# A change to a kernel

A Trainium2 kernel in raw Bass. Each change is traced through the code before it is run; then its result is given, and at the end why.

## The inputs

The reference program's inputs, by name, type and shape:

~~~text
x: float32 [16, 100, 256]
ctx_1024: float32 [16, 361, 256]
mask_Bx1x1xS2_ff1: float32 [16, 1, 1, 361]
L0_xattn_wq: float32 [256, 256]
L0_xattn_bq: float32 [256]
L0_xattn_wk: float32 [256, 256]
L0_xattn_bk: float32 [256]
L0_xattn_wv: float32 [256, 256]
L0_xattn_bv: float32 [256]
L0_xattn_wo: float32 [256, 256]
L0_xattn_bo: float32 [256]
L0_ffn_norm_g: float32 [256]
L0_ffn_norm_b: float32 [256]
L0_ffn_slot_g: float32 [256]
L0_ffn_slot_b: float32 [256]
L0_ffn_scale: float32 [1]
L0_ffn_slot_embeds: float32 [16, 64, 256]
L0_ffn_Wg: float32 [16, 256, 512]
L0_ffn_bg: float32 [16, 512]
L0_ffn_Wu: float32 [16, 256, 512]
L0_ffn_bu: float32 [16, 512]
L0_ffn_Wd: float32 [16, 512, 256]
L0_ffn_bd: float32 [16, 256]
~~~

## The kernel

This version passes the check below. Parts that the changes do not touch are left out, as marked.

~~~python
from contextlib import ExitStack
import concourse.bass as bass
from concourse import mybir
ALU = mybir.AluOpType
ACT = mybir.ActivationFunctionType
AX = mybir.AxisListType
F32 = mybir.dt.float32
F32R = mybir.dt.float32r
BF16 = mybir.dt.bfloat16
F16 = mybir.dt.float16
P = 128
BANK = 512
B, N, S, D = 16, 100, 361, 256
H = 16
HD = D // H
# ... lines 16 to 18 left out
E, SL, F = 16, 64, 512
# ... lines 20 to 22 left out
ROWS_B = ROWS_A + 2
KC, NKC = 121, 3
KLAST = S - KC * (NKC - 1)
HH = H // 2
HB = HH // 2
# ... lines 28 to 30 left out
NBUF = 3
SLOTS = 15
AT = {
    "rows": 0, "max": 0, "heads": 2, "maxT": 8, "max_parts": 9,
# ... lines 35 to 41 left out
V_GROUPS = [(0, 2), (2, 3)]
def kc_size(j):
    return KC if j < NKC - 1 else KLAST
def at(ap, b):
    v = ap[bass.ds(b, 1)]
    names = " ".join("abcd"[:len(v.shape) - 1])
    return v.rearrange(f"o {names} -> (o {names.split()[0]}) {' '.join(names.split()[1:])}")
def at_mid(t, b):
    return t[:, bass.ds(b, 1), :].rearrange("p o d -> p (o d)")
def v_part(t, r, j0, j1, kn):
    return t[0:kn, j0:j1, :, r * HD:(r + 1) * HD]
def v_heads(t, j0, j1, kn):
    return t[0:kn, j0:j1, :].rearrange("p j (h d) -> p j h d", d=HD)
def v_ps_heads(t, kn):
    return t[0:kn].rearrange("p j (h d) -> p j h d", d=HD)
SC = E * SL // P
# ... lines 58 to 63 stand in the diff
def bu_col(t, pair, e, c):
    return t[:, 1, bass.ds(2 * pair + e, 1), c]
SLOTS_RT = 6
AT_RT = {
    "lcopy": 0, "tokmax": 1, "e_comb": 2, "lT": (0, 2), "slotmax": (2, 4), "e_disp": (2, 2),
    "rz": 1, "rz_slot": 0, "combT": (0, 0), "combT_out": (0, 1), "dispT": (5, 5), "dispT_out": (5, 5),
    "xnT": 0, "xnT_out": 0, "logits": 4,
    "ln1": 0, "ln2": 3, "ln3": 4,
}
def attention_phase(nc, ctx, a, keep):
# ... lines 74 to 76 left out
    def sb(name, shape, dt):
        return ctx.enter_context(nc.sbuf_tensor(name, shape, dt))
    def sem(name):
        return ctx.enter_context(nc.semaphore(name))
    def banks(name):
        return [ctx.enter_context(nc.psum_tensor(f"{name}{i}", [P, BANK], F32)) for i in range(2)]
    proj, rows_ps, cols_ps, out_ps = banks("at_proj"), banks("at_rows"), banks("at_cols"), banks("at_out")
# ... lines 84 to 88 left out
    y_ps = proj[1][0:N, D:2 * D]
    v_ps = [proj[0][:, :].rearrange("p (j d) -> p j d", j=2), proj[1][:, D:2 * D].rearrange("p (j d) -> p j d", j=1)]
    o_ps = [t[0:N, 0:HH * OW].rearrange("p (h w) -> p h w", h=HH) for t in out_ps]
    w = {n: sb(f"w_{n}", [P, 2, D], F32) for n in ("q", "k", "v", "o")}
    bq, bk = sb("bq", [P, 2], F32), sb("bk", [P, 2], F32)
    bv, bo = sb("bv", [N, D], F32), sb("bo", [N, D], F32)
    mask_in, mask_f, mask_r = sb("mask_in", [B, S], F32), sb("mask_f", [B, S], F32), sb("mask_r", [B, S], F32)
    mask_p = sb("mask_p", [B, 3, S], BF16)
# ... lines 97 to 99 left out
    xl, xlT = sb("xl", [N, D], F32), sb("xlT", [P, 2, N], F32)
# ... lines 101 to 103 left out
    v_r = sb("v_r", [KC, NKC, D], F32)
# ... lines 105 to 111 left out
    att_n, att = sb("att_n", [N, H, HD], F32), sb("att", [N, D], F32)
    attT = sb("attT", [P, 2, N], F32)
    slot, seT = sb("slot", [P, SC, D], F32), keep["seT"]
    slot_g, slot_b, scale = sb("slot_g", [P, D], F32), sb("slot_b", [P, D], F32), sb("scale", [P, 1], F32)
    slot_st, slot_mv, slot_rs = sb("slot_st", [P, SC, 6], F32), sb("slot_mv", [P, SC, 2], F32), sb("slot_rs", [P, SC], F32)
    slot_ve = sb("slot_ve", [P, SC], F32)
    slot_in, slot_gain, slot_stats, slot_means, slot_var, slot_rstd, slot_norm, slot_scaled, slot_ready, seT_done, seT_ready = (
        sem(n) for n in ("slot_in", "slot_gain", "slot_stats", "slot_means", "slot_var", "slot_rstd", "slot_norm",
                         "slot_scaled", "slot_ready", "seT_done", "seT_ready"))
    kq_dram = [nc.dram_tensor(f"kq_parts{i}", [D, 3, S + N], BF16, kind="Internal").ap() for i in range(NBUF)]
    mask_dram = nc.dram_tensor("mask_parts", [B, 3, S], BF16, kind="Internal").ap()
    w_in = {n: sem(f"w{n}_in") for n in w}
    bias_in, vec_in, mask_ld = sem("qk_bias_in"), sem("vec_in"), sem("mask_ld")
    mask_step, mask_done, mask_stored = sem("mask_step"), sem("mask_done"), sem("mask_stored")
    rows_set, rows_set_pool, ones_set = sem("rows_set"), sem("rows_set_pool"), sem("ones_set")
    ctx_in, x_in, base_ready = [sem(f"ctx_in{i}") for i in range(3)], [sem(f"x_in{i}") for i in range(2)], sem("base_ready")
    ln_stats, ln_mv, ln_var, ln_rstd, xl_ready = sem("ln_stats"), sem("ln_mv"), sem("ln_var"), sem("ln_rstd"), sem("xl_ready")
    xlT_done, xlT_ready, q_done, k_done, v_done = sem("xlT_done"), sem("xlT_ready"), sem("q_done"), sem("k_done"), sem("v_done")
    k_f_ready, q_f_ready = sem("k_f_ready"), sem("q_f_ready")
    kq_hi, kq_res, kq_mid, kq_lo = sem("kq_hi"), sem("kq_res"), sem("kq_mid"), sem("kq_lo")
    parts_stored, kq_in = sem("parts_stored"), [sem(f"kq_in{i}") for i in range(NBUF)]
    v_hi, v_res, v_mid, v_lo = sem("v_hi"), sem("v_res"), sem("v_mid"), sem("v_lo")
    s_done, max_ready, maxT_done, max_hi, max_lo = sem("s_done"), sem("max_ready"), sem("maxT_done"), sem("max_hi"), sem("max_lo")
    maxrow_in = sem("maxrow_in")
    st_done, p_f_ready, p_hi, p_lo_dve, p_lo_pool, pv_done = (
        sem("st_done"), sem("p_f_ready"), sem("p_hi"), sem("p_lo_dve"), sem("p_lo_pool"), sem("pv_done"))
    osum_ready, rden_ready, attn_ready, att_ready = sem("osum_ready"), sem("rden_ready"), sem("attn_ready"), sem("att_ready")
    attT_done, attT_ready, y_done, x1_ready = sem("attT_done"), sem("attT_ready"), sem("y_done"), sem("x1_ready")
    def steps(eng, step):
        for t in range(-3, 3):
            step(t, t, 0)
        trips = (B - 7) // NBUF
# ... lines 144 to 146 left out
        for t in range(NBUF * trips + 3, B + 2):
            step(t, t, 0)
    def stages(t):
        return 0 <= t - 1 < B, 0 <= t < B, 0 <= t + 1 < B, 0 <= t + 2 < B, 0 <= t + 3 < B
# ... lines 151 to 164 left out
    waited = keep["waited"]
    block = ctx.enter_context(nc.Block())
    @block.sync
    def _(sp):
        def load_w(n):
            sp.dma_start(w[n][:], a["w" + n].rearrange("(c p) n -> p c n", p=P)).then_inc(w_in[n], 16)
        def load_ctx(n, par, done=ctx_in[2]):
            sp.dma_start(cx[par][:], at(ctxT, n).rearrange("(c p) k -> p c k", p=P)).then_inc(done, 16)
# ... lines 173 to 178 left out
        sp.dma_start(x_all[:, 4:B], x[4:B].rearrange("b n d -> n b d")).then_inc(x_in[1], 16)
# ... lines 180 to 182 left out
        def step(b, t, trip):
            out, weights, maxima, values, keys = stages(t)
            if maxima:
                m, i = b + 1, (t + 1) % NBUF
                sp.wait_ge(max_hi, m + 1)
                sp.wait_ge(max_lo, m + 1)
                for r in range(2):
                    sp.dma_start(kq[i][ROWS_A + r:ROWS_A + r + 1, :, S:S + N], max_p[:, r, :]).then_inc(maxrow_in, 16)
                if t + 4 < B:
                    sp.wait_ge(v_done, 2 * m + 2)
                    sp.sem_inc(waited, 1)
                    load_ctx(b + 4, (t + 4) % NBUF)
            if keys:
                p, i = b + 3, (t + 3) % NBUF
                if weights:
                    sp.wait_ge(st_done, NB * (b + 1))
                if t < 0:
                    if p < 2:
                        sp.wait_ge(rows_set, p + 1)
                    else:
                        sp.wait_ge(rows_set_pool, 1)
                sp.dma_start(kq[i][3 * 32:ROWS_A, :, 0:S],
                             at(mask_dram, p).rearrange("r (o k) -> r o k", o=1).broadcast_to([3, H, S])
                             ).then_inc(kq_in[i], 16)
                sp.wait_ge(kq_hi, p + 1)
                sp.wait_ge(kq_mid, p + 1)
                sp.wait_ge(kq_lo, p + 1)
                sp.dma_start(kq_dram[i].rearrange("(c p) r k -> p c r k", p=P), kq_p[:]).then_inc(parts_stored, 16)
                sp.wait_ge(parts_stored, 16 * p + 16)
                by_head = kq_dram[i].rearrange("(h d) r k -> d h r k", d=HD)
                for n, (kp, qp) in enumerate(PRODUCTS):
                    rows = slice(HD * n, HD * n + HD)
                    sp.dma_start(kq[i][rows, :, 0:S], by_head[:, :, kp, 0:S]).then_inc(kq_in[i], 16)
                    sp.dma_start(kq[i][rows, :, S:S + N], by_head[:, :, qp, S:S + N]).then_inc(kq_in[i], 16)
        steps(sp, step)
    @block.gpsimd
    def _(pool):
        def residual(lo, hi):
            nc.gpsimd.tensor_tensor(x1_all[:, lo:hi], x_all[:, lo:hi], bo[:].rearrange("p (o d) -> p o d", o=1).broadcast_to([N, hi - lo, D]),
                                    ALU.add).then_inc(base_ready, 1)
        def step(b, t, trip):
            out, weights, maxima, values, keys = stages(t)
            p, n, m = b + 3, b + 2, b + 1
            if keys:
# ... lines 227 to 229 left out
                pool.sem_inc(waited, 1)
                nc.gpsimd.tensor_scalar(var_eps[:], mv[:, 1:2], LN_EPS, None, ALU.add).then_inc(ln_var, 1)
# ... lines 232 to 235 left out
            if values:
                for g, (j0, j1) in enumerate(V_GROUPS):
# ... lines 238 to 251 left out
            if t == -2:
                pool.wait_ge(slot_means, SC)
                nc.gpsimd.tensor_scalar(slot_ve[:], slot_mv[:, :, 1], LN_EPS, None, ALU.add).then_inc(slot_var, 1)
# ... lines 255 to 265 left out
            gain, bias = (v[:].rearrange("p (o d) -> p o d", o=1).broadcast_to([P, SC, D]) for v in (slot_g, slot_b))
# ... lines 267 to 270 left out
            if t == B - 2:
                pool.wait_ge(slot_scaled, 1)
                nc.gpsimd.tensor_tensor(slot[:], slot[:], bias, ALU.add).then_inc(slot_ready, 1)
        steps(pool, step)
    @block.vector
    def _(dve):
# ... lines 277 to 279 left out
        nc.vector.tensor_scalar(mask_f[:], mask_in[:], -1.0, MASK_ADD * SCALE_INV, ALU.add, ALU.mult).then_inc(mask_step, 1)
# ... lines 281 to 301 left out
        def part(s, b, t, trip):
# ... lines 303 to 323 left out
            if s == AT["ln"] and keys:
# ... lines 325 to 329 left out
                dve.sem_inc(waited, 1)
# ... lines 331 to 338 left out
            if s == AT["sum"] and out:
# ... lines 340 to 342 left out
                for g in range(2):
                    hs = slice(HH * g, HH * g + HH)
                    nc.vector.tensor_reduce(o_sum[:, hs, :], o_ps[g][:, :, 0:3 * HD].rearrange("p h (r d) -> p h d r", r=3),
                                            AX.X, ALU.add).then_inc(osum_ready, 1)
# ... lines 347 to 379 left out
        def step(b, t, trip):
            for s in range(SLOTS):
                part(s + SLOTS, b - 1, t - 1, trip)
                part(s, b, t, trip)
            if t == -2:
                slot_embeddings()
        steps(dve, step)
    @block.scalar
    def _(act):
# ... lines 389 to 397 left out
        for t, n, rows in ((slot_g, "slot_g", P), (slot_b, "slot_b", P), (scale, "scale", P), (keep["norm_g"], "norm_g", N), (keep["norm_b"], "norm_b", N)):
            act.dma_start(t[:], a[n].partition_broadcast(rows)).then_inc(slot_in, 16)
        act.wait_ge(bias_in, 32)
        def part(s, b, t, trip):
# ... lines 402 to 421 left out
            if weights and u in range(NB):
                i, kn = u // 2, kc_size(u // 4)
                src = cols_ps[u % 2][0:kn, 0:HB * N].rearrange("p (h n) -> p h n", n=N)
                hs = slice(HB * (u % 2), HB * (u % 2) + HB)
# ... lines 426 to 464 left out
        def step(b, t, trip):
            for s in range(SLOTS):
                part(s + SLOTS, b - 1, t - 1, trip)
                part(s, b, t, trip)
            if t == B - 1:
                for g in range(SC // 2):
                    act.wait_ge(seT_done, g + 1)
                    nc.scalar.activation(seT[:, :, 2 * g * P:(2 * g + 2) * P], rows_ps[g % 2][:, :].rearrange("p (c s) -> p c s", c=2),
                                         ACT.Copy).then_inc(seT_ready, 1)
        steps(act, step)
    @block.tensor
    def _(pe):
        pe.wait_ge(keep["ident_set"], 2)
        pe.wait_ge(ones_set, NBUF)
        def part(s, b, t, trip):
# ... lines 480 to 492 left out
            def scores_t(u):
# ... lines 494 to 499 left out
                for e in range(HB):
                    h = (u % 4) * HB + e
                    mm = nc.tensor.matmul(cols_ps[u % 2][0:kn, e * N:e * N + N], kq[t % NBUF][0:ROWS_B, h, j * KC:j * KC + kn],
                                          kq[t % NBUF][0:ROWS_B, h, S:S + N], start=True, stop=True)
                mm.then_inc(st_done, 1)
            def weighted(i):
# ... lines 506 to 513 left out
                for e in range(HH):
                    h = (i % 2) * HH + e
                    for part, pt in enumerate((p_h, p_l)):
                        mm = nc.tensor.matmul(o_ps[i % 2][:, e, :], pt[i][0:kn, e, :], v3[t % NBUF][0:kn, j, h, :],
# ... lines 518 to 520 left out
            def keys_proj(c):
# ... lines 522 to 534 left out
                for kc in range(2):
                    mm = nc.tensor.matmul(k_ps[c], w["k"][:, kc, c * P:(c + 1) * P], cx_p[:, kc, :], start=(kc == 0), stop=(kc == 1))
                mm.then_inc(k_done, 1)
            def values_proj(j):
# ... lines 539 to 547 left out
                for kc in range(2):
                    mm = nc.tensor.matmul(v_ps[g][0:kn, j - V_GROUPS[g][0], :], cx_n[:, kc, j * KC:j * KC + kn], w["v"][:, kc, :],
# ... lines 550 to 557 left out
            if keys:
# ... lines 559 to 561 left out
                if s == AT["xlT"]:
                    pe.wait_ge(xl_ready, p + 1)
                    pe.wait_ge(k_f_ready, 2 * p + 1)
                    for c in range(2):
                        mm = nc.tensor.transpose(xlT_ps[:, c, :], xl[:, c * P:(c + 1) * P], ident[0:N, 0:N])
                    mm.then_inc(xlT_done, 1)
                if s == AT["q"]:
# ... lines 569 to 571 left out
                    for c in range(2):
                        for kc in range(2):
                            mm = nc.tensor.matmul(q_ps[:, c, :], w["q"][:, kc, c * P:(c + 1) * P], xlT[:, kc, :], start=(kc == 0), stop=(kc == 1))
                    mm.then_inc(q_done, 1)
            if out:
                if s == AT["attT"]:
# ... lines 578 to 583 left out
                    for c in range(2):
                        mm = nc.tensor.transpose(attT_ps[:, c, :], att[:, c * P:(c + 1) * P], ident[0:N, 0:N])
                    mm.then_inc(attT_done, 1)
                if s == AT["y"]:
# ... lines 588 to 590 left out
                    for kc in range(2):
                        mm = nc.tensor.matmul(y_ps, attT[:, kc, :], w["o"][:, kc, :], start=(kc == 0), stop=(kc == 1))
# ... lines 593 to 602 left out
        def step(b, t, trip):
            for s in range(SLOTS):
                part(s + SLOTS, b - 1, t - 1, trip)
                part(s, b, t, trip)
            if t == B - 1:
                pe.wait_ge(slot_ready, 1)
                pe.wait_ge(max_lo, B)
                for g in range(SC // 2):
                    if g >= 2:
                        pe.wait_ge(seT_ready, g - 1)
                    for c in range(2):
                        for j in range(2):
                            mm = nc.tensor.transpose(rows_ps[g % 2][:, (2 * c + j) * P:(2 * c + j + 1) * P], slot[:, 2 * g + j, c * P:(c + 1) * P], ident[:])
                    mm.then_inc(seT_done, 1)
        steps(pe, step)
def routing_phase(nc, ctx, a, keep):
    x1_all, xn_all, ident, neg_half, seT = keep["x1"], keep["xn"], keep["ident"], keep["neg_half"], keep["seT"]
    norm_g, norm_b = keep["norm_g"], keep["norm_b"]
    combine_dram, dispatch_dram = keep["combine_dram"], keep["dispatch_dram"]
    def sb(name, shape, dt):
        return ctx.enter_context(nc.sbuf_tensor(name, shape, dt))
    def sem(name):
        return ctx.enter_context(nc.semaphore(name))
    def psum(name, shape):
        return ctx.enter_context(nc.psum_tensor(name, shape, F32))
# ... lines 628 to 641 left out
    l1_stats, l1_mv, l1_ve, l1_rs, l1_ready = (sem("l1_" + n) for n in ("stats", "mv", "ve", "rs", "ready"))
    l2_stats, l2_mv, l2_ve, l2_rs, l2_n, l2_g, xn_ready = (sem("l2_" + n) for n in ("stats", "mv", "ve", "rs", "n", "g", "ready"))
    xn_kept, xnT_done, xnT_ready, logits_done = sem("xn_kept"), sem("xnT_done"), sem("xnT_ready"), sem("logits_done")
    tokmax_ready, ecomb_ready, lcopy_ready, rz_ready = (sem(n) for n in ("tokmax_ready", "ecomb_ready", "lcopy_ready", "rz_ready"))
    lT_done, slotmax_ready, edisp_ready, rzs_ready, dispn_ready = (
        sem(n) for n in ("lT_done", "slotmax_ready", "edisp_ready", "rzs_ready", "dispn_ready"))
    combT_done, combT_ready, comb_stored = sem("combT_done"), sem("combT_ready"), keep["comb_stored"]
    dispT_done, dispT_ready, disp_stored = sem("dispT_done"), sem("dispT_ready"), keep["disp_stored"]
# ... lines 650 to 658 left out
    waited = keep["waited"]
    block = ctx.enter_context(nc.Block())
    @block.sync
    def _(sp):
        def step(b, t):
            weights, exps, logit, norm = stages(t)
            if t == B - 2:
                sp.wait_ge(disp_stored, 16 * (B - 3))
                sp.dma_start(keep["disp"][:, 0:BH], dispatch_dram[0, :, 0:BH]).then_inc(keep["disp_first"][0], 16)
            if weights:
                sp.wait_ge(combT_ready, 2 * b)
                sp.dma_start(combine_dram[:, :, bass.ds(b - 1, 1), :].rearrange("j p o n -> p j (o n)"), combT[:]).then_inc(comb_stored, 16)
                sp.wait_ge(dispT_ready, 2 * b)
                sp.dma_start(dispatch_dram[:, :, bass.ds(b - 1, 1), :].rearrange("j n o s -> n j (o s)"),
                             dispT[:].rearrange("n (j s) -> n j s", j=SC)).then_inc(disp_stored, 16)
        steps(sp, step)
    @block.gpsimd
    def _(pool):
        def step(b, t):
            weights, exps, logit, norm = stages(t)
            p = b + 2
            if weights:
                pool.wait_ge(edisp_ready, SC * b)
                pool.wait_ge(rzs_ready, b)
                if t >= 2:
                    pool.wait_ge(dispT_done, 2 * (b - 1))
                nc.gpsimd.tensor_tensor(disp_n[:], e_disp[:], rz_slot[:].rearrange("p (j o) -> p j o", o=1).broadcast_to([P, SC, N]),
                                        ALU.mult).then_inc(dispn_ready, 1)
            if norm:
                pool.wait_ge(l1_mv, p + 1)
                pool.sem_inc(waited, 1)
                nc.gpsimd.tensor_scalar(ve[:], mv[:, 1:2], LN_EPS, None, ALU.add).then_inc(l1_ve, 1)
                pool.wait_ge(l1_ve, p + 1)
                if t >= -1:
                    pool.wait_ge(l1_ready, p)
                nc.gpsimd.tensor_tensor(rs[:], ve[:], neg_half[0:N, :], ALU.pow).then_inc(l1_rs, 1)
                pool.wait_ge(l2_mv, p + 1)
                pool.sem_inc(waited, 1)
                nc.gpsimd.tensor_scalar(ve2[:], mv2[:, 1:2], LN_EPS, None, ALU.add).then_inc(l2_ve, 1)
                pool.wait_ge(l2_ve, p + 1)
                if t >= -1:
                    pool.wait_ge(l2_n, p)
                nc.gpsimd.tensor_tensor(rs2[:], ve2[:], neg_half[0:N, :], ALU.pow).then_inc(l2_rs, 1)
            if t in (-1, 0):
                load_gate_up(pool, a, keep, t + 1, 0)
            if t == 1:
                load_hidden_bias(pool, a, keep)
                for e in range(2):
                    load_down(pool, a, keep, e, 0)
        steps(pool, step)
    @block.vector
    def _(dve):
        def part(s, b, t):
# ... lines 712 to 719 left out
            if weights and s == AT_RT["rz"]:
                dve.wait_ge(ecomb_ready, b)
                nc.vector.reciprocal(keep["rz"][:, bass.ds(b - 1, 1)], z_tok[:]).then_inc(rz_ready, 1)
# ... lines 723 to 739 left out
            if norm and s == AT_RT["ln1"]:
                nc.vector.bn_stats(st[:], at_mid(x1_all, p)).then_inc(l1_stats, 1)
                dve.wait_ge(l1_stats, p + 1)
                dve.sem_inc(waited, 1)
                nc.vector.bn_aggr(mv[:], st[:]).then_inc(l1_mv, 1)
            if norm and s == AT_RT["ln2"]:
# ... lines 746 to 750 left out
                dve.sem_inc(waited, 1)
                nc.vector.bn_aggr(mv2[:], st2[:]).then_inc(l2_mv, 1)
            if norm and s == AT_RT["ln3"]:
# ... lines 754 to 761 left out
                nc.vector.tensor_tensor(xn[:], y3[:], norm_b[:], ALU.add).then_inc(xn_ready, 1)
        def step(b, t):
            for s in range(SLOTS_RT):
                part(s + SLOTS_RT, b - 1, t - 1)
                part(s, b, t)
            if t in (1, B - 2):
                weights_lo(nc, dve, keep, 0 if t == 1 else 1, 0)
        steps(dve, step)
    @block.scalar
    def _(act):
        def part(s, b, t):
# ... lines 773 to 803 left out
            if logit and s == AT_RT["xnT_out"]:
                act.wait_ge(xn_ready, n + 1)
                act.sem_inc(waited, 1)
# ... lines 807 to 811 left out
        def step(b, t):
            for s in range(SLOTS_RT):
                part(s + SLOTS_RT, b - 1, t - 1)
                part(s, b, t)
            if t in (1, B - 2):
                weights_hi(nc, act, keep, 0 if t == 1 else 1, 0)
        steps(act, step)
    @block.tensor
    def _(pe):
        def part(s, b, t):
            weights, exps, logit, norm = stages(t)
            n = b + 1
            for g in range(2):
                if weights and s == AT_RT["combT"][g]:
# ... lines 826 to 828 left out
                    for j in range(SG):
                        s0 = (g * SG + j) * P
                        mm = nc.tensor.transpose(out_ps[:, g, j * N:(j + 1) * N], e_comb[:, s0:s0 + P], ident[0:N, 0:N])
                    mm.then_inc(combT_done, 1)
                if exps and s == AT_RT["lT"][g]:
# ... lines 834 to 836 left out
                    for j in range(SG):
                        s0 = (g * SG + j) * P
                        mm = nc.tensor.transpose(lT_ps[:, g, j * N:(j + 1) * N], l_sb[:, s0:s0 + P], ident[0:N, 0:N])
                    mm.then_inc(lT_done, 1)
                if weights and s == AT_RT["dispT"][g]:
                    pe.wait_ge(dispn_ready, b)
                    pe.wait_ge(combT_ready, 2 * (b - 1) + g + 1)
                    for j in range(SG):
                        mm = nc.tensor.transpose(out_ps[0:N, g, j * P:(j + 1) * P], disp_n[:, g * SG + j, :], ident[:])
                    mm.then_inc(dispT_done, 1)
            if logit and s == AT_RT["xnT"]:
# ... lines 848 to 850 left out
                for c in range(2):
                    mm = nc.tensor.transpose(xnT_ps[:, c, :], xn[:, c * P:(c + 1) * P], ident[0:N, 0:N])
                mm.then_inc(xnT_done, 1)
            if logit and s == AT_RT["logits"]:
# ... lines 855 to 857 left out
                for g in range(2):
                    for c in range(2):
                        mm = nc.tensor.matmul(logits[0:N, g, :], xnT[:, c, :], seT[:, c, g * BANK:(g + 1) * BANK], start=(c == 0), stop=(c == 1))
                mm.then_inc(logits_done, 1)
        def step(b, t):
            for s in range(SLOTS_RT):
                part(s + SLOTS_RT, b - 1, t - 1)
                part(s, b, t)
        steps(pe, step)
def expert_weights(nc, ctx):
    def sb(name, shape, dt):
        return ctx.enter_context(nc.sbuf_tensor(name, shape, dt))
    def sems(name):
        return [ctx.enter_context(nc.semaphore(f"{name}{e}")) for e in range(2)]
    return {
# ... lines 873 to 875 left out
        "wd": [sb(f"wd{e}", [P, FC, D], F32) for e in range(2)],
        "bd": [sb(f"bd{e}", [P, D], F32) for e in range(2)],
        "bgu": sb("bgu", [P, 2, E, FC], F32),
        "disp": sb("disp", [N, B, P], F32),
        "disp_first": sems("disp_first"), "disp_in": sems("disp_in"),
        "bias_in": ctx.enter_context(nc.semaphore("bias_in")),
# ... lines 882 to 884 left out
def load_gate_up(eng, a, keep, e, pair):
    for i, n in enumerate(("Wg", "Wu")):
        src = at(a[n].rearrange("e (c p) f -> e p c f", p=P), 2 * pair + e)
        eng.dma_start(keep["wgu"][e][:, :, i, :], src).then_inc(keep["wgu_in"][e], 16)
def load_down(eng, a, keep, e, pair):
    ex = 2 * pair + e
    eng.dma_start(keep["wd"][e][:], at(a["Wd"].rearrange("e (c p) d -> e p c d", p=P), ex)).then_inc(keep["wd_in"][e], 16)
# ... lines 892 to 902 left out
def expert_phase(nc, ctx, a, keep, out):
    acc, xn_all, rz = keep["x1"], keep["xn"], keep["rz"]
    combine_dram, dispatch_dram = keep["combine_dram"], keep["dispatch_dram"]
    def sb(name, shape, dt):
        return ctx.enter_context(nc.sbuf_tensor(name, shape, dt))
    def sem(name):
        return ctx.enter_context(nc.semaphore(name))
    def psum(name, shape):
        return ctx.enter_context(nc.psum_tensor(name, shape, F32))
    gate_ps = [psum(f"gate{i}", [P, ROWS]) for i in range(2)]
# ... lines 913 to 920 stand in the diff
    bias_in, wd_in, wl_ready = keep["bias_in"], keep["wd_in"], keep["wl_ready"]
    wdh_ready, wdl_ready = keep["wdh_ready"], keep["wdl_ready"]
    slot_h = [sb(f"slot_h{i}", [P, 2, 2, BH, SL], F32R) for i in range(2)]
# ... lines 924 to 939 stand in the diff
            step(pair, False, False)
        step(E // 2 - 1, False, True)
    waited = keep["waited"]
    block = ctx.enter_context(nc.Block())
    @block.sync
# ... lines 945 to 971 stand in the diff
                    pool.wait_ge(wl_ready[e], pair + 1)
                    pool.sem_inc(waited, 1)
                    load_gate_up(pool, a, keep, e, pair + 1)
                pool.wait_ge(slots_done, 4 * (2 * pair + 2))
                pool.sem_inc(waited, 1)
                for h in range(2):
                    hb = slice(BH * h, BH * h + BH)
                    pool.dma_start(disp[:, hb], at(dispatch_dram, pair + 1)[:, hb]).then_inc(disp_in[h], 16)
# ... lines 980 to 986 stand in the diff
                    pool.sem_inc(waited, 1)
# ... lines 988 to 1010 stand in the diff
            slots_lo(0, 0, r)
        def step(pair, first, last):
            for h in range(2):
                hs = 2 * pair + h
                nxt = not (last and h == 1)
                prev = not (first and h == 0)
                for e in range(2):
                    u = 2 * hs + e
                    for c in range(FC):
                        dve.wait_ge(up_done, FC * u + c + 1)
                        dve.wait_ge(gelu_ready, FC * u + c + 1)
                        nc.vector.scalar_tensor_tensor(gate[c % 2][:], up_ps[c % 2][:], bu_col(bgu, pair, e, c), gate[c % 2][:],
                                                       ALU.add, ALU.mult).then_inc(hid_ready, 1)
                        dve.wait_ge(hidh_ready, FC * u + c + 1)
                        if not (first and h == 0 and e == 0):
                            dve.wait_ge(down_done, 2 * u)
                        nc.vector.tensor_tensor(hid_l[:, c, :], gate[c % 2][:], hid_h[:, c, :].bitcast(F32), ALU.subtract).then_inc(hidl_ready, 1)
                        if h == 0 and c == 2:
                            dve.wait_ge(wdh_ready[e], pair + 1)
                            if not first:
                                dve.wait_ge(down_done, 2 * u - 2)
                            nc.vector.tensor_tensor(wd_l[e][:], wd[e][:], wd_h[e][:].bitcast(F32), ALU.subtract).then_inc(wdl_ready[e], 1)
                        r = 2 * e + c // 2
# ... lines 1034 to 1063 stand in the diff
        def step(pair, first, last):
            for h in range(2):
                hs = 2 * pair + h
                nxt = not (last and h == 1)
                for e in range(2):
                    u = 2 * hs + e
                    for c in range(FC):
                        act.wait_ge(gate_done, FC * u + c + 1)
                        if not (first and h == 0 and e == 0 and c < 2):
                            act.wait_ge(hidl_ready, FC * u + c - 1)
                        act.sem_inc(waited, 1)
                        nc.scalar.activation(gate[c % 2][:], gate_ps[c % 2][:], ACT.Gelu, bias=bg_col(bgu, pair, e, c)).then_inc(gelu_ready, 1)
                        act.wait_ge(hid_ready, FC * u + c + 1)
                        if not (first and h == 0 and e == 0):
                            act.wait_ge(down_done, 2 * u)
                        nc.scalar.activation(hid_h[:, c, :], gate[c % 2][:], ACT.Copy).then_inc(hidh_ready, 1)
                        if h == 0 and c == 1:
                            act.wait_ge(wd_in[e], 32 * pair + 32)
                            if not first:
                                act.wait_ge(down_done, 2 * u - 2)
                            nc.scalar.activation(wd_h[e][:], wd[e][:], ACT.Copy).then_inc(wdh_ready[e], 1)
                        if c % 2 == 0 and nxt:
                            slots_hi(hs + 1, 1 - h, 2 * e + c // 2, first and h == 0)
                    if h == 1 and not last:
                        act.wait_ge(up_done, FC * u + FC)
                        weights_hi(nc, act, keep, e, pair + 1)
        pairs(act, step)
# ... lines 1091 to 1105 stand in the diff
            if r >= 2:
                pe.wait_ge(sl_ready, r - 1)
            slots(0, 0, r)
        def step(pair, first, last):
            for h in range(2):
                hs = 2 * pair + h
                nxt = not (last and h == 1)
                prev = not (first and h == 0)
                for e in range(2):
                    u = 2 * hs + e
                    pe.wait_ge(sl_ready, 4 * hs + 4)
                    pe.wait_ge(wl_ready[e], pair + 1)
                    for c in range(FC):
                        if not (first and h == 0 and e == 0 and c < 2):
                            pe.wait_ge(gelu_ready, FC * u + c - 1)
                            pe.wait_ge(hid_ready, FC * u + c - 1)
                        for i, (bank, done) in enumerate(((gate_ps[c % 2], gate_done), (up_ps[c % 2], up_done))):
                            k = 0
                            for wt, st in ((wgu_h, slot_h), (wgu_h, slot_l), (wgu_l, slot_h)):
                                for kc in range(2):
                                    mm = nc.tensor.matmul(bank[:], wt[e][:, kc, i, c * P:(c + 1) * P],
                                                          st[h][:, kc, e, :, :].rearrange("p b s -> p (b s)"), start=(k == 0), stop=(k == 5))
                                    k += 1
                            mm.then_inc(done, 1)
                        r = 2 * e + c // 2
                        if c % 2 == 0 and nxt:
                            if r == 0:
                                if first and h == 0:
# ... lines 1134 to 1156 stand in the diff
                        for c in cs:
                            if t == 0:
                                pe.wait_ge(hidh_ready, FC * u + c + 1)
                                pe.wait_ge(hidl_ready, FC * u + c + 1)
                            for k, (ht, wt) in enumerate(((hid_h, wd_h[e]), (hid_h, wd_l[e]), (hid_l, wd_h[e]))):
                                mm = nc.tensor.matmul(down_ps[t // 2][:, t % 2, :], ht[:, c, t * P:(t + 1) * P], wt[:, c, :],
                                                      start=(c == 0 and k == 0), stop=(c == FC - 1 and k == 2))
# ... lines 1164 to 1174 stand in the diff
        keep = {
            "x1": ctx.enter_context(nc.sbuf_tensor("x1", [N, B, D], F32)),
            "xn": ctx.enter_context(nc.sbuf_tensor("xn", [N, B, D], F32)),
            "ident": ctx.enter_context(nc.sbuf_tensor("ident", [P, P], F32)),
            "neg_half": ctx.enter_context(nc.sbuf_tensor("neg_half", [P, 1], F32)),
            "ident_set": ctx.enter_context(nc.semaphore("ident_set")),
            "rz": ctx.enter_context(nc.sbuf_tensor("rz", [N, B], F32)),
            "comb_stored": ctx.enter_context(nc.semaphore("comb_stored")),
            "disp_stored": ctx.enter_context(nc.semaphore("disp_stored")),
            "waited": ctx.enter_context(nc.semaphore("waited")),
            "combine_dram": nc.dram_tensor("combine", [SC, P, B, N], F32, kind="Internal").ap(),
            "dispatch_dram": nc.dram_tensor("dispatch", [SC, N, B, P], F32, kind="Internal").ap(),
# ... lines 1187 to 1197 left out
        with ExitStack() as early:
            keep["seT"] = early.enter_context(nc.sbuf_tensor("seT", [P, 2, E * SL], F32, side="right"))
            for n in ("norm_g", "norm_b"):
                keep[n] = early.enter_context(nc.sbuf_tensor(n, [N, D], F32, side="right"))
# ... lines 1202 to 1205 left out
            keep["dispT"] = ctx.enter_context(nc.sbuf_tensor("dispT", [N, E * SL], F32))
# ... lines 1207 to 1210 left out
def kernel(**inputs):
# ... lines 1212 to 1216 left out
    arrays = {
        "x": arr("x"),
        "ctxT": arr("ctx_1024").transpose(0, 2, 1),
        "mask": arr("mask_Bx1x1xS2_ff1").reshape(B, S),
        "slot_embeds": arr("L0_ffn_slot_embeds"),
        "bg": arr("L0_ffn_bg").reshape(E, FC, P).transpose(2, 0, 1),
        "bu": arr("L0_ffn_bu").reshape(E, FC, P).transpose(2, 0, 1),
# ... lines 1224 to 1231 left out
    out = nc.dram_tensor("out_x", (B, N, D), F32, kind="ExternalOutput").ap()
# ... lines 1233 to 1235 left out
~~~

## The check

Each version is built for the chip and then run in the instruction-level simulator with its race detector on. The run must end, and the outputs must be finite and agree with the reference within bounds. A version can fail by a data race, a semaphore race, a deadlock, NaN or inf, wrong values, a read of memory that it has not written, or a refusal by the build. The simulator fills memory that was never written with NaN and refuses most reads of bytes that still belong to an earlier tile. The race detector takes semaphore waits and drains, with what follows from them, as order. Queue order serves between TensorE's matmuls and transposes, except in the row-tile case below; on another engine it does not order a compute instruction's write after an earlier compute instruction's read, whatever the distance. It also counts as data races, when nothing orders them, two engines on one PSUM bank and 32-partition quadrant, reads included; two matmuls from different row tiles of one tiling mode into one bank and quadrant; and two Pool instructions in which different Q7 cores both read or both write the same 16 partitions, the cores being counted from each operand's start partition. A wait on an engine's compute instruction covers its earlier compute instructions. Most reads of SBUF or PSUM bytes last written under another tensor's name are refused, padding included.

## Change 1, to the kernel above

~~~diff
--- before.py
+++ after.py
@@ -58,6 +58,7 @@
 SG = SC // 2
 BH = B // 2
 ROWS = BH * SL
+NT = ROWS // P
 FC = F // P
 def bg_col(t, pair, e, c):
     return t[:, 0, bass.ds(2 * pair + e, 1), c]
@@ -913,8 +914,9 @@
     up_ps = [psum(f"up{i}", [P, ROWS]) for i in range(2)]
     down_ps = [psum(f"down{i}", [P, 2, D]) for i in range(2)]
     mix_ps = [psum(f"mix{i}", [P, BANK]) for i in range(2)]
+    mix_pair = [t[:, :].rearrange("p (j d) -> p j d", j=2) for t in mix_ps]
     disp, disp_in = keep["disp"], keep["disp_in"]
-    comb = sb("comb", [P, B, N], F32)
+    comb = sb("comb", [P, 2, B // 2, N], F32)
     wgu_h, wgu_l, wd, bd, bgu = (keep[n] for n in ("wgu_h", "wgu_l", "wd", "bd", "bgu"))
     wd_h = [sb(f"wd_h{e}", [P, FC, D], F32R) for e in range(2)]
     wd_l = [sb(f"wd_l{e}", [P, FC, D], F32R) for e in range(2)]
@@ -924,16 +926,19 @@
     slot_l = [sb(f"slot_l{i}", [P, 2, 2, BH, SL], F32R) for i in range(2)]
     gate = [sb(f"gate_sb{i}", [P, ROWS], F32) for i in range(2)]
     hid_h, hid_l = sb("hid_h", [P, FC, ROWS], F32R), sb("hid_l", [P, FC, ROWS], F32R)
-    eo = [sb(f"eo{e}", [P, ROWS // P, D], F32) for e in range(2)]
-    eo_pair = [sb(f"eo_pair{i}", [P, BH, D], F32) for i in range(2)]
+    eo = [[sb(f"eo{h}{e}", [P, NT, D], F32) for e in range(2)] for h in range(2)]
     comb_in = sem("comb_in")
     slots_done, sh_ready, sl_ready = sem("slots_done"), sem("sh_ready"), sem("sl_ready")
     gate_done, up_done, gelu_ready, hid_ready = sem("gate_done"), sem("up_done"), sem("gelu_ready"), sem("hid_ready")
     hidh_ready, hidl_ready = sem("hidh_ready"), sem("hidl_ready")
     down_done, eo_ready = sem("down_done"), sem("eo_ready")
-    eo_moved = [[sem(f"eo_moved{h}{e}") for e in range(2)] for h in range(2)]
     comb_done, acc_ready = sem("comb_done"), sem("acc_ready")
     out_stored = sem("out_stored")
+    def load_combine(pair):
+        for x in range(2):
+            for e in range(2):
+                rows = at(combine_dram, pair)[e * SL:(e + 1) * SL].rearrange("s (h x t) n -> s h x (t n)", h=2, x=2)
+                nc.gpsimd.dma_start(comb[x * SL:(x + 1) * SL, e].rearrange("s (h t) n -> s h (t n)", h=2), rows[:, :, x, :]).then_inc(comb_in, 16)
     def pairs(eng, step):
         step(0, True, False)
         with eng.Fori(1, E // 2 - 1) as pair:
@@ -945,27 +950,19 @@
     def _(sp):
         sp.wait_ge(keep["disp_stored"], 16 * B)
         sp.dma_start(disp[:, BH:B], dispatch_dram[0, :, BH:B]).then_inc(keep["disp_first"][1], 16)
-        def step(pair, first, last):
-            for h in range(2):
-                for e in range(2):
-                    u = 4 * pair + 2 * h + e
-                    sp.wait_ge(eo_ready, 2 * u + 2)
-                    sp.sem_inc(waited, 1)
-                    if not first:
-                        sp.wait_ge(comb_done, 4 * (2 * pair + h - 1))
-                    dst = eo_pair[h][e * SL:(e + 1) * SL].rearrange("s (t two) d -> s t two d", two=2)
-                    for odd in range(2):
-                        sp.dma_start(dst[:, :, odd, :], eo[e][odd * SL:(odd + 1) * SL]).then_inc(eo_moved[h][e], 16)
-        pairs(sp, step)
-        for rounds, lo, hi in ((4 * E - 4, 0, BH), (4 * E - 2, BH, BH + 4), (4 * E, BH + 4, B)):
+        sp.wait_ge(acc_ready, 4 * E - 4)
+        sp.dma_start(out[0:BH].rearrange("b n d -> n b d"), acc[:, 0:BH]).then_inc(out_stored, 16)
+        for rounds, t in ((4 * E - 2, 0), (4 * E, 2)):
             sp.wait_ge(acc_ready, rounds)
-            sp.dma_start(out[lo:hi].rearrange("b n d -> n b d"), acc[:, lo:hi]).then_inc(out_stored, 16)
-        sp.wait_ge(out_stored, 48)
+            for x in range(2):
+                lo = BH + NT * x + t
+                sp.dma_start(out[lo:lo + 2].rearrange("b n d -> n b d"), acc[:, lo:lo + 2]).then_inc(out_stored, 16)
+        sp.wait_ge(out_stored, 80)
     @block.gpsimd
     def _(pool):
         pool.wait_ge(keep["comb_stored"], 16 * B)
         pool.wait_ge(keep["disp_stored"], 16 * B)
-        pool.dma_start(comb[:], combine_dram[0]).then_inc(comb_in, 16)
+        load_combine(0)
         def step(pair, first, last):
             if not last:
                 for e in range(2):
@@ -980,7 +977,7 @@
             if not first:
                 pool.wait_ge(comb_done, 8 * pair)
                 pool.sem_inc(waited, 1)
-                pool.dma_start(comb[:], at(combine_dram, pair)).then_inc(comb_in, 16)
+                load_combine(pair)
             if not last:
                 for e in range(2):
                     pool.wait_ge(eo_ready, 2 * (4 * pair + 2 + e) + 2)
@@ -988,23 +985,25 @@
                     load_down(pool, a, keep, e, pair + 1)
         pairs(pool, step)
     def slots_round(r):
-        return r // 2, range(4 * (r % 2), 4 * (r % 2) + 4)
+        return r // 2, r % 2
+    def slots_of(t, m, x):
+        return t[:, m].rearrange("p e (t x) s -> p x t e s", x=2)[:, x]
     @block.vector
     def _(dve):
         dve.wait_ge(bias_in, 32)
         def slots_lo(hs, h, r):
-            m, bs = slots_round(r)
+            m, x = slots_round(r)
             dve.wait_ge(sh_ready, 4 * hs + r + 1)
-            dst = slot_l[h][:, m, :, bs[0]:bs[-1] + 1, :].rearrange("p e b s -> p b e s")
-            hi = slot_h[h][:, m, :, bs[0]:bs[-1] + 1, :].rearrange("p e b s -> p b e s").bitcast(F32)
+            dst = slots_of(slot_l[h], m, x)
+            hi = slots_of(slot_h[h], m, x).bitcast(F32)
             nc.vector.tensor_tensor(dst, mix_ps[r % 2][:, :].rearrange("p (b e s) -> p b e s", b=4, e=2), hi, ALU.subtract).then_inc(sl_ready, 1)
-        def combine_add(hs, h, r, start):
+        def combine_add(hs, h, r, start, banks=down_ps):
             dve.wait_ge(comb_done, 4 * hs + r + 1)
             if not (h == 0 and r == 0 and start):
                 dve.wait_ge(acc_ready, 4 * hs + r)
-            for i in range(2):
-                b = BH * h + 2 * r + i
-                add = nc.vector.scalar_tensor_tensor(acc[:, b, :], mix_ps[1 - r % 2][0:N, i * D:(i + 1) * D], rz[:, b:b + 1], acc[:, b, :],
+            for x in range(2):
+                b = BH * h + NT * x + r
+                add = nc.vector.scalar_tensor_tensor(acc[:, b, :], banks[x][0:N, 0, :], rz[:, b:b + 1], acc[:, b, :],
                                                      ALU.mult, ALU.add)
             add.then_inc(acc_ready, 1)
         for r in range(4):
@@ -1034,30 +1033,30 @@
                         if c % 2 == 0 and nxt:
                             dve.wait_ge(slots_done, 4 * (hs + 1) + r + 1)
                             slots_lo(hs + 1, 1 - h, r)
-                        if c % 2 == 1 and prev:
-                            combine_add(hs - 1, 1 - h, r, first)
+                        if c in (1, 2) and prev:
+                            combine_add(hs - 1, 1 - h, 2 * e + c - 1, first)
                     for g in range(2):
                         dve.wait_ge(down_done, 2 * u + g + 1)
-                        if not (first and h == 0):
-                            dve.wait_ge(eo_moved[1 - h][e], 32 * pair + 32 * h)
+                        if not first:
+                            dve.wait_ge(comb_done, 4 * (hs - 1))
                         dve.wait_ge(wd_in[e], 32 * pair + 32)
-                        nc.vector.tensor_tensor(eo[e][:, 2 * g:2 * g + 2, :], down_ps[g][:],
+                        nc.vector.tensor_tensor(eo[h][e][:, 2 * g:2 * g + 2, :], down_ps[g][:],
                                                 bd[e][:].rearrange("p (o d) -> p o d", o=1).broadcast_to([P, 2, D]), ALU.add).then_inc(eo_ready, 1)
                     if h == 1 and not last:
                         weights_lo(nc, dve, keep, e, pair + 1)
             if last:
                 for r in range(4):
-                    combine_add(2 * pair + 1, 1, r, False)
+                    combine_add(2 * pair + 1, 1, r, False, (down_ps, mix_pair)[r % 2])
         pairs(dve, step)
     @block.scalar
     def _(act):
         act.wait_ge(bias_in, 32)
         def slots_hi(hs, h, r, first):
-            m, bs = slots_round(r)
+            m, x = slots_round(r)
             act.wait_ge(slots_done, 4 * hs + r + 1)
             if not first:
                 act.wait_ge(up_done, FC * (2 * hs - 2))
-            dst = slot_h[h][:, m, :, bs[0]:bs[-1] + 1, :].rearrange("p e b s -> p b e s")
+            dst = slots_of(slot_h[h], m, x)
             nc.scalar.activation(dst, mix_ps[r % 2][:, :].rearrange("p (b e s) -> p b e s", b=4, e=2), ACT.Copy).then_inc(sh_ready, 1)
         for r in range(4):
             slots_hi(0, 0, r, True)
@@ -1091,15 +1090,16 @@
     @block.tensor
     def _(pe):
         def slots(hs, h, r):
-            m, bs = slots_round(r)
-            for i, j in enumerate(bs):
-                b = BH * h + j
+            m, x = slots_round(r)
+            for i in range(NT):
+                b = BH * h + NT * x + i
                 mm = nc.tensor.matmul(mix_ps[r % 2][:, i * P:(i + 1) * P], xn_all[:, b, m * P:(m + 1) * P], disp[:, b, :], start=True, stop=True)
             mm.then_inc(slots_done, 1)
-        def combine(hs, h, r):
-            for i in range(2):
-                j = 2 * r + i
-                mm = nc.tensor.matmul(mix_ps[1 - r % 2][0:N, i * D:(i + 1) * D], comb[:, BH * h + j, :], eo_pair[h][:, j, :], start=True, stop=True)
+        def combine(hs, h, r, banks=down_ps):
+            for e in range(2):
+                for x in range(2):
+                    rows = slice(x * SL, x * SL + SL)
+                    mm = nc.tensor.matmul(banks[x][0:N, 0, :], comb[rows, e, NT * h + r, :], eo[h][e][rows, r, :], start=(e == 0), stop=(e == 1))
             mm.then_inc(comb_done, 1)
         pe.wait_ge(keep["disp_first"][0], 16)
         for r in range(4):
@@ -1134,23 +1134,19 @@
                                     pe.wait_ge(keep["disp_first"][1], 16)
                                 else:
                                     pe.wait_ge(disp_in[1 - h], 16 * pair + 16 * h)
-                            if prev:
-                                if not (first and r == 0):
-                                    pe.wait_ge(acc_ready, 4 * (hs - 1) + r)
-                            elif r >= 2:
-                                pe.wait_ge(sl_ready, 4 * (hs + 1) + r - 1)
+                            pe.wait_ge(sl_ready, 4 * (hs + 1) + r - 1)
                             slots(hs + 1, 1 - h, r)
-                        if c % 2 == 1 and prev:
-                            if r == 0:
-                                for x in range(2):
-                                    pe.wait_ge(eo_moved[1 - h][x], 32 * pair + 32 * h)
-                                pe.wait_ge(comb_in, 16 * pair + 16 * h)
-                            if nxt:
-                                pe.wait_ge(sl_ready, 4 * (hs + 1) + r)
-                            elif r >= 1:
-                                pe.wait_ge(acc_ready, 4 * (hs - 1) + r - 1)
-                            combine(hs - 1, 1 - h, r)
+                        if c == 1 and prev:
+                            pe.wait_ge(eo_ready, 2 * u)
+                            if e == 0:
+                                pe.wait_ge(comb_in, 64 * pair + 64 * h)
+                        if c == 2 and prev:
+                            pe.wait_ge(acc_ready, 4 * (hs - 1) + 2 * e + 1)
+                        if c in (1, 2) and prev:
+                            combine(hs - 1, 1 - h, 2 * e + c - 1)
                     pe.wait_ge(wdl_ready[e], pair + 1)
+                    if prev:
+                        pe.wait_ge(acc_ready, 4 * (hs - 1) + 2 * e + 2)
                     for t, cs in DOWN_ORDER:
                         if t % 2 == 0 and cs[0] == 0 and not (first and h == 0 and e == 0):
                             pe.wait_ge(eo_ready, 2 * u - 1 + t // 2)
@@ -1164,11 +1160,11 @@
                         if t % 2 == 1:
                             mm.then_inc(down_done, 1)
             if last:
-                for x in range(2):
-                    pe.wait_ge(eo_moved[1][x], 32 * pair + 32)
+                pe.wait_ge(eo_ready, 4 * E)
                 for r in range(4):
-                    pe.wait_ge(acc_ready, 4 * (2 * pair + 1) + r - 1)
-                    combine(2 * pair + 1, 1, r)
+                    if r >= 2:
+                        pe.wait_ge(acc_ready, 4 * (2 * pair + 1) + r - 1)
+                    combine(2 * pair + 1, 1, r, (down_ps, mix_pair)[r % 2])
         pairs(pe, step)
 def build(nc, a, out):
     with ExitStack() as ctx:
~~~

### Trace

1. Hunks in order.
 - `NT = ROWS // P` = 512/128 = 4.
 - `mix_pair` gives two [128, 2, 256] views of the `mix_ps` banks. `comb` becomes [P, 2, 8, N].
 - `eo` becomes four [128, 4, 256] buffers. `eo_pair` and `eo_moved` go.
 - `load_combine` is new: four Pool DMAs, 64 on `comb_in` per load.
 - The SP loop that moved `eo` is removed. Output is stored by five DMAs, `out_stored` 80.
 - `slots_round`, `slots_of`, `slots_lo`, `slots_hi`, `slots`: a round is now (m, x) over batches 4x..4x+3, placed at positions 2t+x.
 - `combine_add`, `combine`: new banks (`down_ps`), two-part accumulation, moved to c = 1 and 2.
 - DVE's `eo` write waits on `comb_done`. PE waits are rewritten, and a final combine alternates `down_ps` and `mix_pair`.

2. Space and names. Old `eo` plus `eo_pair` took 8 + 16 KiB per partition; new `eo` takes 16 KiB. `comb` stays at 1600 floats. Use falls by 8 KiB. PSUM allocation is unchanged.

3. Does the slot permutation agree end to end? `slots` writes column i*128 of `mix_ps[r % 2]` from batch 8h+4x+i. `slots_of` views (t x) as x, t, so i=t goes to position 2t+x. Gate columns are flattened (b s), so down tile t takes columns 128t..128t+127: partition 64x+s holds position 2t+x, which is batch 8h+4x+t. `eo[h][e][64x+s, t]` is therefore batch 8h+4x+t. `combine_add` uses `b = BH * h + NT * x + r`, the same with t=r. Example h=1, x=1, r=2: batch 14 on both sides. The four rounds (m=0,1; x=0,1) fill every position of both slot tensors before `sl_ready` reaches 4*hs+4. The map is consistent.

4. Does `comb` match? Source partitions are e*64..e*64+63 of the pair, free (h x t) with batch 8h+4x+t, taken at x. Destination is partitions x*64.., index e, then (h t) = 4h+t. Both sides are [64, 2, 400], and t and n merge contiguously on both. `combine` reads `comb[rows, e, NT * h + r, :]`, batch 8h+4x+r. Partitions 0..63 and 64..127, both e and all 8 indices are written, so nothing is read unwritten.

5. Is the split contraction legal for TensorE? Operands start at partition 0 or 64 on both sides with K=64; output starts at partition 0 with M=100. The result is 256 fp32 columns, half a bank. The Trainium skill's PSUM page says two TensorE writes from different row tiles of one tiling mode into one bank and quadrant collide. Here x=0 goes to `banks[0]` and x=1 to `banks[1]`, different banks; e=0 and e=1 of one x share a row tile and a bank. The order is (0,0), (0,1), (1,0), (1,1), with `start=(e == 0)`. As the same page states for `first_mm`, a start clears bits only in its own bank, so the interleaved groups do not disturb each other. Both halves sum once.

6. Are the `down_ps` banks free when combine enters? Take pair 0, h=1, e=0: hs=1, u=2. At c=1 PE waits `eo_ready` 4: units 0 and 1 both evacuated, which also covers the data in `eo[0][0]` and `eo[0][1]`. `combine(0, 0, 0)` runs, then DVE adds. At c=2 PE waits `acc_ready` 1, then runs r=1. Before down it waits `acc_ready` 2. At e=1, u=3: `eo_ready` 6, r=2; `acc_ready` 3, r=3; `acc_ready` 4 before down. Every crossing between full-height and 64-row matmuls in these banks is separated by a completed DVE read, so queue order across row tiles is not relied upon. Middle pair 3, h=0, e=0: hs=6, u=12, waits 24, then 21 and 22. These match 4*5+1 and 4*5+2.

7. Are `eo` buffers overwritten early? DVE waits `comb_done` 4*(hs-1) before writing `eo[h][e]`. The last reader is the combine of hs-2, whose count ends at 4*(hs-2)+4 = 4*(hs-1). For pair 0 there is no earlier reader of either h. The count is exact.

8. Are `mix_ps` banks free for slots? The wait is `sl_ready` 4*(hs+1)+r-1. With hs=0: r=0 waits 3 (round 2 of hs 0 out of bank 0), r=1 waits 4, r=2 waits 5, r=3 waits 6. Each names the previous round in that bank. `slots_lo` waits `sh_ready`, so the ACT read is covered too. Combine no longer uses these banks inside the loop, so the removed `acc_ready` branch leaves nothing open.

9. Can the moved waits cycle? In unit u DVE has written `eo` of u-1 before starting. At c=1 its add needs PE's combine at c=1, which needs only that `eo_ready`. PE at c=2 waits for that add; DVE reaches it with `up_done` for c=1 already issued. DVE at c=2 needs gate and up c=2, slots r=2e+1 and `wdh_ready` (ACT at c=1), none behind PE's down. PE at c=3 needs gelu and hid of c=1, both past. It then waits `wdl_ready` and the c=2 add. No cycle appears.

10. `comb_in` counts. Pair 0, h=1 waits 64; pair 1, h=0 waits 64, h=1 waits 128; pair 7, h=1 waits 512. The load for pair p follows `comb_done` 8p, reached in h=0 of pair p with e=1, c=2, after PE waited 64p. So loads never overlap and only the full sum of four DMAs meets each wait. Pool's preceding `slots_done` 8p+8 is also met in h=0, before PE needs `comb_in` in h=1. The readers of the old `comb` are finished by then.

11. DVE adds. Within one `combine_add` the two batches differ by 4. Across calls `acc_ready` 4*hs+r covers earlier writes. The skipped wait is the very first only. Partitions 0..99 are both written and read.

12. The tail. `eo_ready` 4*16 = 64 equals 32 units times 2. r=0 goes to `down_ps`, free. r=1 goes to `mix_pair`, whose last reads lie before `sl_ready` 4*hs+4 waited at the unit's start. r=2 waits `acc_ready` 61, the r=0 add; r=3 waits 62. DVE picks the same tuple by r % 2, so its reads and PE's next writes are in different banks.

13. Output. `acc_ready` 60 completes hs=14, batches 0..7. 62 completes r=0,1: batches 8,9 and 12,13. 64 completes 10,11 and 14,15. The five stores cover all sixteen, and 5*16 = 80. The removed SP loop's `eo_ready` and `comb_done` waits served only the moves into `eo_pair`, which no longer exists; `eo` itself is guarded by steps 6, 7 and 12.

14. Access patterns: `slots_of` yields [p, 4, 2, 64] with strides 128, 512, 1, the same three free dims as before, and the DVE and ACT operands still match the bank view in shape.

15. Weighing: no fault was found. The riskiest new access is the 64-row matmul pair into the shared `down_ps` banks. `pe.wait_ge(eo_ready, 2 * u)` on entry, the `acc_ready` waits on exit and `banks[x]` between row tiles close it. The forecast is that the version passes, with small residual doubt about the builder's treatment of the fp32 half-height matmuls.

Verdict before the run: it passes the check (chance of passing: 88 in 100).

### Result

The version passed the check. It also gave the right result on a Trainium2 chip.

## Why change 1 passed

A near version failed with a data race:

~~~text
PsumBankConflict: PSUM bank conflict (core 0): DVE READ(down0) and the earlier PE WRITE(down0) both use PSUM bank 4, partitions 0-31, and nothing orders them: the earlier instruction is PE instruction #3665 and engine DVE is only synchronized with PE instructions through #3648.
Prior Instruction I-8729 :  PE Matmult out=[dt.float32@down0_set+256:[[512, 100], [1, 256]]] in=[dt.float32@eo00_set+256:[[1024, 64], [1, 256]], dt.float32@comb_set+100:[[1600, 64], [1, 100]]] start_tensor_calc=True stop_tensor_calc=False tile_size=(64, 128) tile_position=(0, 0) 
[cut]
~~~

From that version to this one (the hunks that bear on the fault; one other is left out):

~~~diff
--- before.py
+++ after.py
@@ -997,5 +998,5 @@
             hi = slots_of(slot_h[h], m, x).bitcast(F32)
             nc.vector.tensor_tensor(dst, mix_ps[r % 2][:, :].rearrange("p (b e s) -> p b e s", b=4, e=2), hi, ALU.subtract).then_inc(sl_ready, 1)
-        def combine_add(hs, h, r, start):
+        def combine_add(hs, h, r, start, banks=down_ps):
             dve.wait_ge(comb_done, 4 * hs + r + 1)
             if not (h == 0 and r == 0 and start):
@@ -1003,5 +1004,5 @@
             for x in range(2):
                 b = BH * h + NT * x + r
-                add = nc.vector.scalar_tensor_tensor(acc[:, b, :], down_ps[x][0:N, r % 2, :], rz[:, b:b + 1], acc[:, b, :],
+                add = nc.vector.scalar_tensor_tensor(acc[:, b, :], banks[x][0:N, 0, :], rz[:, b:b + 1], acc[:, b, :],
                                                      ALU.mult, ALU.add)
             add.then_inc(acc_ready, 1)
@@ -1046,5 +1047,5 @@
             if last:
                 for r in range(4):
-                    combine_add(2 * pair + 1, 1, r, False)
+                    combine_add(2 * pair + 1, 1, r, False, (down_ps, mix_pair)[r % 2])
         pairs(dve, step)
     @block.scalar
@@ -1095,9 +1096,9 @@
                 mm = nc.tensor.matmul(mix_ps[r % 2][:, i * P:(i + 1) * P], xn_all[:, b, m * P:(m + 1) * P], disp[:, b, :], start=True, stop=True)
             mm.then_inc(slots_done, 1)
-        def combine(hs, h, r):
+        def combine(hs, h, r, banks=down_ps):
             for e in range(2):
                 for x in range(2):
                     rows = slice(x * SL, x * SL + SL)
-                    mm = nc.tensor.matmul(down_ps[x][0:N, r % 2, :], comb[rows, e, NT * h + r, :], eo[h][e][rows, r, :], start=(e == 0), stop=(e == 1))
+                    mm = nc.tensor.matmul(banks[x][0:N, 0, :], comb[rows, e, NT * h + r, :], eo[h][e][rows, r, :], start=(e == 0), stop=(e == 1))
             mm.then_inc(comb_done, 1)
         pe.wait_ge(keep["disp_first"][0], 16)
@@ -1140,4 +1141,6 @@
                             if e == 0:
                                 pe.wait_ge(comb_in, 64 * pair + 64 * h)
+                        if c == 2 and prev:
+                            pe.wait_ge(acc_ready, 4 * (hs - 1) + 2 * e + 1)
                         if c in (1, 2) and prev:
                             combine(hs - 1, 1 - h, 2 * e + c - 1)
@@ -1162,5 +1165,5 @@
                     if r >= 2:
                         pe.wait_ge(acc_ready, 4 * (2 * pair + 1) + r - 1)
-                    combine(2 * pair + 1, 1, r)
+                    combine(2 * pair + 1, 1, r, (down_ps, mix_pair)[r % 2])
         pairs(pe, step)
 def build(nc, a, out):
~~~

The place most likely to break was the reuse of the `down_ps` banks by two consecutive combine rounds. A DVE add reads `banks[x][0:N, 0, :]` while PE may already be writing the next round into the same bank and quadrants. In the loop, PE's `pe.wait_ge(acc_ready, 4 * (hs - 1) + 2 * e + 1)` at c = 2 holds round 2e+1 until the add of round 2e is complete. In the tail, `(down_ps, mix_pair)[r % 2]` puts neighbouring rounds in different banks, and `acc_ready` 61 and 62 free each bank for rounds 2 and 3.

The near version used `down_ps[x][0:N, r % 2, :]`, a different half of the same bank, and had no wait at c = 2. Its message names a PE write at `down0_set+256` from `eo00_set+256` and `comb_set+100`: h = 0, e = 0, x = 0, r = 1, with start set. The DVE read of `down0` is not printed in full, but the counts point to the round 0 add at c = 1. Between the last matmul of combine round 0 and the first of round 1 PE issues 12 gate and up matmuls and 4 slots matmuls, so #3648 is the end of round 0, which is what the wait on `comb_done` covers. Disjoint columns do not help: the PSUM page and the stated check both count two engines on one bank and quadrant as a conflict, reads included. Separate engines have no queue order between them, so only a wait can order the two, and the near version had none.

The trace in hindsight. The forecast was right. Step 6 decided it for the loop (`acc_ready` 1, 2, 3, 4 for hs = 1; 21 and 22 for hs = 6) and step 12 for the tail (61, 62); these recount correctly. `eo_ready` 64, `comb_in` 512 and `out_stored` 80 also hold.

Step 8's count holds, but its "Each names the previous round in that bank" reaches back, for r = 0 and r = 1, to the previous set of rounds: with hs = 0, r = 0 the wait on 3 names round 2 of hs 0, which is right.

One clause of step 9 is too strong: the combine at c = 1 does not need only `eo_ready`, since at e = 0 PE also waits on `comb_in`. Step 10 shows that this load is issued in time, so the conclusion of step 9 stands. The other steps hold. The first load also needs `comb_stored`, whose wait stands in a printed line. The pass settles step 15's doubt about the builder and half-height fp32 matmuls; the separate chip run supports the values.

To carry over. When matmul output moves into a PSUM bank that another engine still reads, check for a wait on that read before the next write to the bank and quadrant, even when the two use different columns.
